# A change to a kernel

A Trainium2 kernel in raw Bass for eight cores. Each change is traced through the code before it is run; then its result is given, and at the end why.

## The inputs

The reference program's inputs, by name, type and shape, before any split over the cores:

~~~text
x: float32 [2, 2048, 512]
ctx_1024: float32 [2, 77, 512]
mask_SxS_ik1: int32 [2048, 2048]
mask_BxS2_ik0: int32 [2, 77]
L0_xattn_q_w: float32 [512, 512]
L0_xattn_q_b: float32 [512]
L0_xattn_k_w: float32 [512, 512]
L0_xattn_k_b: float32 [512]
L0_xattn_v_w: float32 [512, 512]
L0_xattn_v_b: float32 [512]
L0_xattn_o_w: float32 [512, 512]
L0_xattn_o_b: float32 [512]
L0_xattn_cq_w: float32 [512, 512]
L0_xattn_cq_b: float32 [512]
L0_xattn_ck_w: float32 [512, 512]
L0_xattn_ck_b: float32 [512]
L0_xattn_cv_w: float32 [512, 512]
L0_xattn_cv_b: float32 [512]
L0_xattn_co_w: float32 [512, 512]
L0_xattn_co_b: float32 [512]
L0_xattn_lin1_w: float32 [512, 2048]
L0_xattn_lin1_b: float32 [2048]
L0_xattn_lin2_w: float32 [2048, 512]
L0_xattn_lin2_b: float32 [512]
L0_xattn_ln1_g: float32 [512]
L0_xattn_ln1_b: float32 [512]
L0_xattn_ln2_g: float32 [512]
L0_xattn_ln2_b: float32 [512]
L0_xattn_ln3_g: float32 [512]
L0_xattn_ln3_b: float32 [512]
L1_xattn_Wq: float32 [512, 1024]
L1_xattn_bq: float32 [1024]
L1_xattn_Wk: float32 [512, 1024]
L1_xattn_bk: float32 [1024]
L1_xattn_Wv: float32 [512, 1024]
L1_xattn_bv: float32 [1024]
L1_xattn_Wo: float32 [1024, 512]
L1_xattn_bo: float32 [512]
L1_xattn_gamma: float32 [512]
L1_xattn_beta: float32 [512]
~~~

## The kernel

This version passes the check below. Parts that the changes do not touch are left out, as marked.

~~~python
from contextlib import ExitStack
import concourse.bass as bass
from concourse import mybir
F32 = mybir.dt.float32
F32R = mybir.dt.float32r
BF16 = mybir.dt.bfloat16
I32 = mybir.dt.int32
ALU = mybir.AluOpType
ACT = mybir.ActivationFunctionType
AX = mybir.AxisListType
CORES = 8
P = 128
B, S, D = 2, 2048, 512
SHARE = B * S // CORES
PER_BATCH = S // SHARE
T = SHARE // P
KC = D // P
KEYS = 512
NB = S // KEYS
KT = KEYS // P
WT = 3
WIN = WT * P
OPEN = S - WIN
# ... lines 24 to 30 left out
BANK = 512
UNIT = KC * BANK
KB = 1024
REGION_KB = 152
JH = P // HD0
# ... lines 36 to 42 stand in the diff
LAGS = 4, 9, 11, 12, 13, 15, 16
class Banks:
    def __init__(self, psum, ready, read):
        self.psum, self.ready, self.read = psum, ready, read
        self.at, self.fills, self.turn, self.last = {}, [0] * 8, 0, [None] * 8
    def plan(self, names, banks=None, wide=False):
        for i, name in enumerate(names):
            assert name not in self.at
            if banks is None:
                bank, self.turn = self.turn, (self.turn + 1) % 8
            else:
                bank = banks[i]
            taken = (bank, bank + 1) if wide else (bank,)
            earlier = sorted({self.last[b] for b in taken if self.last[b]})
            self.fills[bank] += 1
            self.at[name] = len(self.at), bank, self.fills[bank], earlier
            for b in taken:
                self.last[b] = bank, self.fills[bank]
# ... lines 61 to 75 left out
    def made(self, name):
        return self.at[name][0] + 1
# ... lines 78 to 83 left out
class Ring:
    def __init__(self, raw, halves, loaded, hi_done, split):
        self.raw, self.halves, self.loaded, self.hi_done, self.split = raw, halves, loaded, hi_done, split
        self.units, self.index, self.pieces, self.whole = [], {}, {}, [0, 0]
        self.n_split = 0
    def add(self, name, src, is_split, done, pieces=None):
        u = self.index[name] = len(self.units)
        if pieces:
            self.pieces[name] = pieces
        else:
            self.whole[u % 2] += 1
        self.units.append((src, self.n_split if is_split else None, done, self.whole[u % 2]))
        self.n_split += is_split
# ... lines 97 to 110 stand in the diff
        u = self.index[name]
        if u >= 2:
            _, s, done, _ = self.units[u - 2]
            if s is None:
# ... lines 115 to 117 left out
        sp.dma_start(self.raw[u % 2][:, :, :].rearrange("p c n -> p (c n)"), self.units[u][0]).then_inc(
            self.loaded[u % 2], 16)
    def round(self, eng, name, parts=range(KC), copy=False):
        u = self.index[name]
        s = self.units[u][1]
        if 0 in parts and s >= 2:
            eng.wait_ge(*[x for x in self.units if x[1] == s - 2][0][2])
        for c in parts:
            self.arrived(eng, name, c)
            hi, src = self.halves[s % 2][0][:, c, :], self.raw[u % 2][:, c, :]
            if copy:
                eng.tensor_copy(hi, src).then_inc(self.hi_done[s % 2], 1)
            else:
                eng.activation(hi, src, ACT.Copy).then_inc(self.hi_done[s % 2], 1)
    def rest(self, eng, name, parts=range(KC)):
        u = self.index[name]
        s = self.units[u][1]
        for c in parts:
            eng.wait_ge(self.hi_done[s % 2], self.split_value(s, c))
            eng.tensor_tensor(self.halves[s % 2][1][:, c, :], self.raw[u % 2][:, c, :],
                              self.halves[s % 2][0][:, c, :].bitcast(F32), ALU.subtract).then_inc(
                                  self.split[s % 2], 1)
    def wait_split(self, pe, name, c):
        s = self.units[self.index[name]][1]
        pe.wait_ge(self.split[s % 2], self.split_value(s, c))
    def all_split(self, name):
        s = self.units[self.index[name]][1]
# ... lines 145 to 147 left out
    def of(self, name):
        return self.halves[self.units[self.index[name]][1] % 2]
    def raw_of(self, name):
        return self.raw[self.index[name] % 2]
class Core:
    def __init__(self, nc, ctx, a, out):
# ... lines 154 to 156 left out
        psum = ctx.enter_context(nc.psum_tensor("psum", [P, 8, BANK], F32))
        self.banks = Banks(psum, self.sem("bank_ready"), [self.sem(f"bank{b}_read") for b in range(8)])
    def sem(self, name):
        return self.ctx.enter_context(self.nc.semaphore(name))
# ... lines 161 to 167 left out
    def at(self, name, kb, shape, dt=F32):
        return self.nc.alloc_sbuf_tensor_at(name, shape, dt, offset=self.region + int(kb * KB))
    def halves_at(self, name, kb, shape):
# ... lines 171 to 173 left out
        return [self.at(f"{name}_hi", kb, shape, F32R), self.at(f"{name}_lo", kb + size / KB, shape, F32R)]
def attention_order():
    for t in range(WT):
        for c in range(KC):
            yield "value", (t, c)
            if t == WT - 1 and c > 0:
# ... lines 180 to 190 left out
    yield "near", 11
    for s in range(SLOTS):
        yield "score", s
        j, r = divmod(s, WT * KC)
# ... lines 195 to 201 stand in the diff
                yield "weigh", (j - 1, 2)
                yield "sum", (j - 1, 0)
                yield "sum", (j - 1, 1)
            if r == 7:
# ... lines 206 to 219 left out
def cross_order(blocks, amid, ahead=0):
    pieces = 2 * blocks
    turn, weigh, product, total, norm, flip, flipped = LAGS
    late = ((("flipped", 0), flipped + pieces), *((("weigh", b), weigh + 2 * b) for b in range(blocks)),
            *((("out", p), product + p) for p in range(pieces)), (("sum", 0), total + pieces),
            (("norm", 0), norm + pieces), (("flip", 0), flip + pieces))
    for i in range(-ahead, 4 * T + flipped - 3 + pieces):
# ... lines 227 to 234 left out
class Setup:
    def __init__(self, k):
# ... lines 237 to 241 left out
        self.made = k.sem("constants_made")
        self.columns_in, self.context_in = k.sem("columns_in"), k.sem("context_in")
# ... lines 244 to 252 left out
    def tensor_warm(self, pe):
        pe.wait_ge(self.made, self.MADE)
        for n in range(WARM):
# ... lines 256 to 260 left out
COLUMN, COLUMNS = {}, 0
for _name, _n in (("q", 4), ("k", 4), ("cq", 4), ("ck", 4), ("lin1", 16), ("q1", 8), ("k1", 8)):
    COLUMN[_name] = COLUMNS
    COLUMNS += _n
# ... lines 265 to 273 stand in the diff
        self.mask_in = [k.sem(f"mask{b}_in") for b in range(NB)]
        self.row_in, self.first_in = k.sem("window_row_in"), k.sem("first_row_in")
        self.bias_made = k.sem("window_bias_made")
        self.seen, self.step = k.sem("mask_seen"), k.sem("choice_step")
    def sync_row(self, sp):
        sp.dma_start(self.row[:, :], self.k.a["mask_first"].unsqueeze(0)).then_inc(self.row_in, 16)
    def sync_first(self, sp):
        sp.dma_start(self.first[:, :], self.k.a["mask_first"].partition_broadcast(P)).then_inc(self.first_in, 16)
    def sync_mask(self, sp, b):
        sp.dma_start(self.mask[b][:, :, :].rearrange("p t n -> p (t n)"),
                     self.k.a["mask_blocks"][b * P:(b + 1) * P, :]).then_inc(self.mask_in[b], 16)
# ... lines 285 to 288 left out
    def vector_look(self, dve, b):
        dve.wait_ge(self.mask_in[b], 16)
        part = self.mask[b][:, :, :] if b < NB - 1 else self.mask[b][:, :, 0:KEYS - WIN]
        dve.tensor_reduce(self.least[:, b:b + 1], part, AX.XY, ALU.min, apply_absolute_value=True).then_inc(
            self.seen, 1)
    def vector_window(self, dve):
# ... lines 295 to 307 stand in the diff
                                 ALU.add).then_inc(self.step, 1)
        dve.wait_ge(self.step, 2)
        dve.scalar_tensor_tensor(self.bad[:, 0:1], self.least[:, NB + 1:NB + 2], 0.0, self.bad[:, 1:2],
                                 ALU.not_equal, ALU.add).then_inc(self.step, 1)
    def tensor(self, pe):
        banks = self.k.banks
# ... lines 314 to 319 left out
        banks = self.k.banks
# ... lines 321 to 324 left out
class Projections:
    def __init__(self, k, setup, choice):
        self.k, self.setup, self.choice = k, setup, choice
        self.x_raw = k.at("own_x_t", 84, [P, KC, SHARE])
        self.x = k.halves_at("own_xt", 92, [P, KC, SHARE])
        self.wx_raw = k.at("window_x", 120, [P, KC, WIN])
        self.wx = k.halves_at("window_xt", 108, [P, KC, WIN])
        self.nat = {"q": k.halves_at("query_chunks", 0, [P, KC, SHARE]), "k": k.halves_at("key_chunks", 120, [P, KC, WIN])}
        self.q = k.at("q_stack", 16, [P, JH, KC, SHARE], F32R)
# ... lines 334 to 340 stand in the diff
        self.q_hi, self.k_hi = k.sem("q_hi"), k.sem("k_hi")
        self.v_row_in = k.sem("v_row_in")
        self.rows_one = k.sem("stack_rows_one")
        self.stacks_in = [k.sem(f"stacks{j}_in") for j in range(JH)]
# ... lines 345 to 352 stand in the diff
        sp.dma_start(self.v_row[:, :], self.k.a["v_b"].partition_broadcast(P)).then_inc(self.v_row_in, 16)
    def evicted(self, sp, name):
        banks = self.k.banks
        for o in range(KC):
            sp.wait_ge(banks.read_of(f"{name}{o}"), banks.drained(f"{name}{o}"))
    def stack(self, sp, name, dst, parts, j):
        for part, h in enumerate(parts):
            sp.dma_start(dst[part * HD0:(part + 1) * HD0, j, :, :].bitcast(F32),
                         self.nat[name][h][j * HD0:(j + 1) * HD0, :, :].bitcast(F32)).then_inc(
                             self.stacks_in[j], 16)
    STACKED = 16 * 7
# ... lines 364 to 367 left out
    def sync_bias(self, sp, j):
        sp.wait_ge(self.rows_one, 2 * j + 2)
        sp.wait_ge(self.choice.bias_made, 1)
        sp.dma_start(self.keys[96:97, j, :, :].bitcast(F32),
                     self.choice.bias[:, :].unsqueeze(1).to_broadcast([1, KC, WIN])).then_inc(self.stacks_in[j], 16)
# ... lines 373 to 392 left out
    def tensor_v(self, pe, t, c):
# ... lines 394 to 396 left out
        if t == 0:
            k.ring.wait_split(pe, "v", c)
        last = product(pe, out, [h[:, c, t * P:(t + 1) * P] for h in self.wx], [h[:, c, :] for h in w],
                       c == 0, c == KC - 1)
# ... lines 401 to 408 stand in the diff
        act.wait_ge(k.banks.ready, k.banks.made(f"{name}{o}"))
        col = COLUMN[name] + o
        width = self.WIDTH[name]
# ... lines 412 to 424 left out
    def vector_x(self, dve, c):
        dve.wait_ge(self.x_hi, c + 1)
        dve.tensor_tensor(self.x[1][:, c, :], self.x_raw[:, c, :], self.x[0][:, c, :].bitcast(F32),
# ... lines 428 to 454 left out
class Context:
    def __init__(self, k, setup, name, heads, hd, k_units, v_units, kb, row_kb, raw_kb):
        self.k, self.setup, self.name, self.hd = k, setup, name, hd
        self.raw = {unit: k.at(f"{unit}_raw", kb8, [P, KC, BANK]) for unit, kb8 in raw_kb.items()}
        self.raw_in = {unit: k.sem(f"{unit}_raw_in") for unit in self.raw}
# ... lines 460 to 462 left out
        self.keys = k.at(f"{name}_keys", kb, [P, self.ng, CTX]) if kb else k.keep(f"{name}_keys", [P, self.ng, CTX])
        self.v = (k.at(f"{name}_values", kb + 2.5, [CTX, self.w]) if kb
                  else k.keep(f"{name}_values", [CTX, self.w]))
        self.row = k.at(f"{name}_v_row", row_kb, [CTX, self.w])
        self.row_in = k.sem(f"{name}_v_row_in")
    def sync(self, sp, unit):
        sp.dma_start(self.raw[unit][:, :, :].rearrange("p c n -> p (c n)"), self.k.a["weights"][WEIGHT[unit]]).then_inc(
            self.raw_in[unit], 16)
    def weights(self, pe, unit):
        if unit in self.raw:
            pe.wait_ge(self.raw_in[unit], 16)
            return self.raw[unit]
        self.k.ring.wait_raw(pe, unit)
        return self.k.ring.raw_of(unit)
    def plan_k(self, units=None, banks=None):
        self.k.banks.plan([f"{self.name}_k{u}" for u in units or range(len(self.k_units))], banks)
    def plan_v(self, units=None, banks=None):
        self.k.banks.plan([f"{self.name}_v{u}" for u in units or range(len(self.v_units))], banks)
    def tensor_k(self, pe, units=None):
# ... lines 482 to 496 left out
    def tensor_v(self, pe, units=None):
        for u in units or range(len(self.v_units)):
# ... lines 499 to 508 left out
    def vector_k(self, dve, units=None):
        banks = self.k.banks
        for u in units or range(len(self.k_units)):
# ... lines 512 to 518 left out
    def vector_v(self, dve):
        banks = self.k.banks
        dve.wait_ge(self.row_in, 16)
        for u in range(len(self.v_units)):
            name = f"{self.name}_v{u}"
            dve.wait_ge(banks.ready, banks.made(name))
            dve.tensor_tensor(self.v[:, u * BANK:(u + 1) * BANK], banks.bank(name)[0:CTX, :],
                              self.row[:, u * BANK:(u + 1) * BANK], ALU.add).then_inc(banks.read_of(name), 1)
class Attention:
    SCALE = float(HD0) ** -0.5
    def __init__(self, k, setup, proj, choice, context):
        self.k, self.setup, self.proj, self.choice, self.context = k, setup, proj, choice, context
        self.weights = [k.at(f"weights{c}", 84 + 8 * c, [P, KC, SHARE]) for c in range(WT)]
        self.both = k.at("weights_added", 108, [P, KC, SHARE])
        self.av, self.sums, self.spread = (
            k.at(n, kb, [P, SHARE]) for n, kb in (("weighed", 78), ("sum_rows", 80), ("inverse_spread", 82)))
        self.quotient = k.at("att_quotient", 116, [P, SHARE])
# ... lines 536 to 538 left out
        self.rows_in = [k.sem(f"most_rows{j}_in") for j in range(JH)]
        self.added, self.weighed = k.sem("weights_added"), k.sem("weighed")
        self.repeated = k.sem("inverse_repeated")
        self.hi_done, self.split = k.sem("att_hi"), k.sem("att_split")
        self.out = proj.nat["q"]
        banks = k.banks
        for what, n in attention_order():
            if what == "value" and n[1] == KC - 1:
                banks.plan([f"v{n[0]}"], [4 + n[0]])
            elif what == "key" and n == KC - 1:
                context.plan_k((0,), [7])
            elif what == "context_value" and n == KC - 1:
                context.plan_v((0,), [4])
# ... lines 552 to 558 stand in the diff
                banks.plan([f"av{n[0]}"], [6])
            elif what == "sum" and n[1] == (1 if n[0] < JH - 1 else WT - 1):
                banks.plan([f"sum{n[0]}"], [7 if n[0] < JH - 1 else 3])
            elif what == "turn":
                banks.plan([f"t{n}"], [7])
            elif what == "spread":
                banks.plan([f"i{n}"], [7])
                if n == JH - 1:
                    banks.read_twice(f"i{n}")
            elif what == "verdict":
                banks.plan(["verdict"], [0])
    def tensor(self, pe):
        banks, proj, ident = self.k.banks, self.proj, self.setup.ident
        for what, n in attention_order():
# ... lines 573 to 578 left out
            elif what == "near":
                j, r = divmod(n, KC * T // 2)
                if r == 0:
                    pe.wait_ge(proj.stacks_in[j], proj.STACKED)
# ... lines 583 to 585 left out
                for i in range(2):
                    o, qt = divmod(2 * r + i, T)
                    last = pe.matmul(out[:, i, 0:WIN], proj.q[0:BIASED_ROWS, j, o, qt * P:(qt + 1) * P],
# ... lines 589 to 597 left out
            elif what == "score":
                j, kt, o = n // (WT * KC), n // KC % WT, n % KC
                if kt == 0 and o == 0:
                    pe.wait_ge(self.rows_in[j], 16)
# ... lines 602 to 604 left out
            elif what == "weigh":
                j, kt = n
                out = banks.claim(pe, f"av{j}") if kt == 0 else banks.bank(f"av{j}")
                if j == 0 and kt == 0:
                    for t in range(WT):
                        pe.wait_ge(banks.read_of(f"v{t}"), banks.drained(f"v{t}"))
                self.wait_exp(pe, (j * WT + kt + 1) * KC - 1)
                for o in range(KC):
                    h = o * JH + j
                    last = pe.matmul(out[o * HD0:(o + 1) * HD0, :], proj.v[:, kt, h * HD0:(h + 1) * HD0],
                                     self.weights[kt][:, o, :], start=kt == 0, stop=kt == WT - 1)
                last.then_inc(*((self.weighed, 1) if kt < WT - 1 else (banks.ready, 1)))
            elif what == "sum":
# ... lines 618 to 620 left out
                if ends:
                    src = self.weights[part]
                    self.wait_exp(pe, (j * WT + part + 1) * KC - 1)
# ... lines 624 to 626 left out
                else:
                    src = self.weights[WT - 1]
                stop = part == (WT - 1 if ends else 1)
# ... lines 630 to 646 left out
            elif what == "verdict":
                self.choice.tensor(pe)
    def exp(self, act, n):
        banks = self.k.banks
        j, kt, o = n // (WT * KC), n // KC % WT, n % KC
        act.wait_ge(banks.ready, banks.made(f"s{n}"))
        if j > 0 and o == 0:
            if kt < WT - 1:
                act.wait_ge(self.weighed, (j - 1) * (WT - 1) + kt + 1)
# ... lines 656 to 660 left out
    def wait_exp(self, eng, n):
        for name in (f"s{n}", f"s{n - 1}"):
            eng.wait_ge(self.k.banks.read_of(name), self.k.banks.drained(name))
    def scalar_rows(self, act, j):
        banks = self.k.banks
        act.wait_ge(banks.ready, banks.made(f"m{j}"))
        if j >= 2:
            act.wait_ge(self.rows_in[j - 2], 16)
        act.activation(self.most_row[j % 2][:, :], banks.bank(f"m{j}")[0:KC * T, 0:P], ACT.Copy).then_inc(
            banks.read_of(f"m{j}"), 1)
    def scalar_send(self, act, j):
        banks = self.k.banks
        act.wait_ge(self.proj.rows_one, 2 * j + 2)
        act.wait_ge(banks.read_of(f"m{j}"), banks.drained(f"m{j}"))
        act.dma_start(self.proj.q[97:98, j, :, :].bitcast(F32).rearrange("a o n -> a (o n)"),
                      self.most_row[j % 2][:, :].bitcast(F32)).then_inc(self.rows_in[j], 16)
    def scalar_av(self, act, j):
        banks = self.k.banks
        act.wait_ge(banks.ready, banks.made(f"av{j}"))
        if j > 0:
            act.wait_ge(banks.read_of(f"i{j - 1}"), banks.drained(f"i{j - 1}"))
        act.activation(self.av[:, :], banks.bank(f"av{j}"), ACT.Copy).then_inc(banks.read_of(f"av{j}"), 1)
    def scalar_sums(self, act, j):
        banks = self.k.banks
        act.wait_ge(banks.ready, banks.made(f"sum{j}"))
        act.activation(self.sums[:, :], banks.bank(f"sum{j}"), ACT.Copy).then_inc(banks.read_of(f"sum{j}"), 1)
    def scalar_hi(self, act, j):
        banks = self.k.banks
        if j == 0:
            for i in range(JH):
                act.wait_ge(self.proj.stacks_in[i], self.proj.STACKED)
        if j < JH - 1:
# ... lines 693 to 695 left out
        for half in range(2):
            cols = slice(half * SHARE // 2, (half + 1) * SHARE // 2)
            act.wait_ge(banks.read_of(f"i{j}"), banks.drained(f"i{j}") + half)
            act.activation(self.out[0][:, j, cols], self.quotient[:, cols], ACT.Copy).then_inc(self.hi_done, 1)
    def vector_near(self, dve, n):
        banks = self.k.banks
        j, r = divmod(n, KC * T // 2)
        dve.wait_ge(banks.ready, banks.made(f"n{n}"))
        dve.tensor_reduce(self.most[j][:, 2 * r:2 * r + 2], banks.pair(f"n{n}")[:, :, 0:WIN], AX.X, ALU.max,
                          negate=True).then_inc(banks.read_of(f"n{n}"), 1)
    def vector_invert(self, dve, j):
        banks = self.k.banks
# ... lines 708 to 713 left out
    def vector_divide(self, dve, j):
        banks = self.k.banks
# ... lines 716 to 723 left out
        for half in range(2):
            cols = slice(half * SHARE // 2, (half + 1) * SHARE // 2)
            dve.tensor_tensor(self.quotient[:, cols], self.av[:, cols], banks.bank(f"i{j}")[:, cols],
                              ALU.mult).then_inc(banks.read_of(f"i{j}"), 1)
    def lo_last(self, dve):
        j = JH - 1
        for half in range(2):
            cols = slice(half * SHARE // 2, (half + 1) * SHARE // 2)
# ... lines 732 to 734 left out
    def lo(self, eng, j):
        eng.wait_ge(self.hi_done, j + 1)
        eng.tensor_tensor(self.out[1][:, j, :], self.quotient[:, :], self.out[0][:, j, :].bitcast(F32),
                          ALU.subtract).then_inc(self.split, 1)
    def gpsimd_add(self, pool, j, o):
        banks = self.k.banks
        self.wait_exp(pool, (j * WT + 1) * KC + o)
# ... lines 742 to 745 left out
class AllKeys:
    SCALE = Attention.SCALE
    def __init__(self, k, setup, proj):
        self.k, self.setup, self.out = k, setup, proj.nat["q"]
        self.keys, self.v = k.at("all_keys", 30, [P, KC, S]), k.at("all_values", 62, [P, S // P, D])
        self.q, self.w, self.x = (k.at(f"all_{n}", kb, [P, KC, BANK]) for n, kb in (("q", 94), ("w", 102), ("x", 110)))
        self.weights, self.mask = k.at("all_weights", 118, [P, S]), k.at("all_mask", 126, [P, NB, KEYS], I32)
        self.weights_t = k.at("all_weights_t", 134, [P, S // P, P])
        self.bias, self.v_row = k.at("all_mask_bias", 142, [P, S], BF16), k.at("all_v_row", 146, [P, D])
        self.lows, self.low, self.sum, self.inverse = (
            k.at(f"all_{n}", 148 + i / 16, [P, w])
            for i, (n, w) in enumerate((("lows", NB), ("low", 1), ("sum", 1), ("inverse", 1))))
        self.banks = Banks(k.banks.psum, k.sem("all_ready"), [k.sem(f"all_bank{b}_read") for b in range(8)])
        self.jobs = [("q", 0)] + [("k", b) for b in range(NB)] + [("v", b) for b in range(NB)]
        self.units = [(qt, o, j) for qt in range(T) for o in range(KC) for j in range(JH)]
# ... lines 761 to 764 left out
        self.w_in, self.x_in, self.row_in, self.mask_in = (k.sem(f"all_{n}_in") for n in ("w", "x", "v_row", "mask"))
        self.biased, self.lowest, self.exped, self.inverted, self.normed, self.hi_done = (
            k.sem(f"all_{n}") for n in ("mask_bias_made", "lowest", "exp_done", "inverted", "normed", "hi_done"))
    def sync(self, sp):
        banks, a = self.banks, self.k.a
        sp.dma_start(self.v_row[:, :], a["v_b"].partition_broadcast(P)).then_inc(self.row_in, 16)
        for n, (name, b) in enumerate(self.jobs):
# ... lines 772 to 777 left out
            sp.dma_start(self.x[:, :, :].rearrange("p c n -> p (c n)"), src).then_inc(self.x_in, 16)
        for t in range(T):
            if t > 0:
                sp.wait_ge(self.biased, t)
            sp.dma_start(self.mask[:, :, :], a["mask_blocks"].rearrange("(b p) n -> p b n", p=P)[
                :, :, t * KEYS:(t + 1) * KEYS]).then_inc(self.mask_in, 16)
    def tensor(self, pe):
        banks, ident = self.banks, self.setup.ident
        for n, (name, b) in enumerate(self.jobs):
            pe.wait_ge(self.w_in, 16 * ("qkv".index(name) + 1))
            pe.wait_ge(self.x_in, 16 * (n + 1))
# ... lines 789 to 798 left out
        for n, (qt, o, j) in enumerate(self.units):
            rows = slice(j * HD0, (j + 1) * HD0)
            for b in range(NB):
                pe.matmul(banks.claim(pe, f"s{n}_{b}"), self.q[rows, o, qt * P:(qt + 1) * P],
                          self.keys[rows, o, b * KEYS:(b + 1) * KEYS], start=True, stop=True).then_inc(
# ... lines 804 to 820 left out
        banks = self.banks
# ... lines 822 to 830 left out
        banks = self.banks
# ... lines 832 to 874 left out
class Tail:
    def __init__(self, k, setup, name, stream, rows, xt):
# ... lines 877 to 879 left out
        self.rows_in = k.sem(f"{name}_rows_in")
        self.biased, self.stats_done, self.var_done = (
            k.sem(f"{name}_{n}") for n in ("residual_biased", "stats_done", "variance_done"))
        self.rstd_steps, self.gained, self.normed = (
            k.sem(f"{name}_{n}") for n in ("rstd_steps", "gained", "normed"))
        self.hi_done = k.sem(f"{name}_xt_hi")
# ... lines 886 to 893 left out
    def sync_rows(self, sp):
        for row, src in zip(self.rows, ("bias", "gain", "shift")):
            sp.dma_start(row[:, :], self.k.a[f"{self.name}_{src}"].partition_broadcast(P)).then_inc(self.rows_in, 16)
    def pool_bias(self, pool, t, before=None):
        pool.wait_ge(self.rows_in, 48)
# ... lines 899 to 905 left out
        banks, x = self.k.banks, self.x[:, t, :]
# ... lines 907 to 930 left out
        banks = self.k.banks
# ... lines 932 to 937 left out
        banks = self.k.banks
# ... lines 939 to 942 left out
        banks = self.k.banks
# ... lines 944 to 955 left out
        banks = self.k.banks
        for t in tiles:
            pe.wait_ge(banks.read_of(self.xn(t)), banks.drained(self.xn(t)))
class Join:
    def __init__(self, k, att, tail):
        self.k, self.att, self.tail = k, att, tail
        tail.plan_ends()
    def tensor(self, pe):
        k, tail = self.k, self.tail
        w = k.ring.of("o")
        pe.wait_ge(self.att.split, JH + 1)
# ... lines 967 to 977 left out
class Cross:
    def __init__(self, k, setup, name, heads, hd, context, before, tail, q_units, o_units, q_kb, at, kd_kb, sc_kb,
                 pt_kb, small_kb, mask_kb=None, amid=None, filler=None):
        self.k, self.setup, self.name, self.hd, self.context = k, setup, name, hd, context
        self.before, self.tail, self.q_units, self.o_units, self.masked = before, tail, q_units, o_units, mask_kb is not None
# ... lines 983 to 988 left out
        self.att = at
# ... lines 990 to 995 left out
        self.zeroed, self.kd_hi, self.kd_split = (k.sem(f"{name}_kd_{n}") for n in ("zeroed", "hi", "split"))
        self.q_hi, self.maxed, self.negated, self.inverted, self.weighted, self.att_hi = (
            k.sem(f"{name}_{n}") for n in ("q_hi", "maxed", "negated", "inverted", "weighted", "att_hi"))
        if self.masked:
# ... lines 1000 to 1002 left out
            self.mask_in, self.mask_made = k.sem("context_mask_in"), k.sem("mask_row_made")
    def plan(self):
        banks = self.k.banks
        for o in range(self.ng):
            if o == 2:
                banks.plan([self.before.xn(T - 1)])
            banks.plan([f"{self.name}_q{o}_0"])
        for what, n in self.order():
            if what == "score":
                banks.plan([f"{self.name}_s{n}"], (n % 3,))
            elif what == "turn":
                banks.plan([f"{self.name}_p{n}"], (3 + n % 2,))
            elif what == "query":
                banks.plan([f"{self.name}_q{n}_1"], (5 + n % 3,))
            elif what == "key":
                self.filler.plan_k((n,), (6 + n,))
            elif what == "weigh":
                banks.plan([f"{self.name}_o{n[0]}{n[1]}"], (5,))
            elif what == "out" and n[1] == 2 * self.gb - 1:
                banks.plan([self.tail.y(n[0])], (6 + n[0] % 2,))
            elif what == "flip" and self.filler:
                t = n[0]
                if t == T - 2:
                    self.filler.plan_v((0, 1), (3, 4))
                if t < T - 1:
                    banks.plan([self.tail.xn(t)], (t,))
# ... lines 1029 to 1037 left out
        banks = self.k.banks
# ... lines 1039 to 1075 left out
    def tensor(self, pe):
        k, banks, name = self.k, self.k.banks, self.name
# ... lines 1078 to 1081 left out
        for what, n in self.order():
# ... lines 1083 to 1130 left out
            elif what == "out":
                t, piece = n
# ... lines 1133 to 1144 left out
        banks, name = self.k.banks, f"{self.name}_q{o}_{half}"
# ... lines 1146 to 1151 left out
        banks, name = self.k.banks, f"{self.name}_q{o}_{half}"
# ... lines 1153 to 1159 left out
        banks, name = self.k.banks, self.name
# ... lines 1161 to 1189 left out
    def vector(self, dve, between):
        banks, name = self.k.banks, self.name
# ... lines 1192 to 1194 left out
        for what, n in self.order(VECTOR_AHEAD):
# ... lines 1196 to 1218 left out
            elif what == "weigh":
# ... lines 1220 to 1222 left out
                dve.tensor_tensor(self.att[1][:, b * KC:(b + 1) * KC, cols], banks.bank(
                    f"{name}_o{t}{b}").rearrange("p (c q) -> p c q", q=P),
                    self.att[0][:, b * KC:(b + 1) * KC, cols].bitcast(F32), ALU.subtract).then_inc(
# ... lines 1226 to 1250 left out
class Feed:
    RING = 3
    def __init__(self, k, setup, before, tail):
        self.k, self.setup, self.before, self.tail = k, setup, before, tail
        self.h = k.halves_at("hidden", 62, [P, NF, SHARE])
        self.raw = k.at("hidden_raw", 126, [P, self.RING, SHARE])
        self.hi_done, self.split, self.used = k.sem("hidden_hi"), k.sem("hidden_split"), k.sem("lin2_used")
# ... lines 1258 to 1298 left out
    def scalar(self, act, f):
        banks = self.k.banks
        for o in range(f * KC, (f + 1) * KC):
# ... lines 1302 to 1306 left out
            act.activation(self.raw[:, o % self.RING, :], banks.bank(f"h{o}"), ACT.Relu, bias=bias).then_inc(
                banks.read_of(f"h{o}"), 1)
    def gpsimd(self, pool, between):
        banks = self.k.banks
        for o in range(NF):
# ... lines 1312 to 1314 left out
            pool.tensor_tensor(self.h[1][:, o, :], self.raw[:, o % self.RING, :], self.h[0][:, o, :].bitcast(F32),
                               ALU.subtract).then_inc(self.split, 1)
def build(nc, a, out):
    with ExitStack() as ctx:
        k = Core(nc, ctx, a, out)
        ready = k.banks.ready
        raw = [k.keep(f"weights_raw{s}", [P, KC, BANK]) for s in range(2)]
        halves = [[k.keep(f"weights_{h}{s}", [P, KC, BANK], F32R) for h in ("hi", "lo")] for s in range(2)]
        k.ring = Ring(raw, halves, *([k.sem(f"unit_{n}{s}") for s in range(2)] for n in ("loaded", "hi", "split")))
# ... lines 1324 to 1328 left out
        k.stream = k.at("stream", 16, [P, T, D])
        rows0, rows1 = ([k.at(f"rows{s}_{n}", kb + 2 * i, [P, D]) for i, n in enumerate(("bias", "gain", "shift"))]
                        for s, kb in enumerate((24, 37)))
        xt = k.halves_at("x_t", 46, [P, KC, SHARE])
# ... lines 1333 to 1335 left out
        banks = k.banks
        choice = Choice(k, setup)
        proj = Projections(k, setup, choice)
        att = Attention(k, setup, proj, choice, c0)
        everywhere = AllKeys(k, setup, proj)
        tail1 = Tail(k, setup, "ln1", k.stream, rows0, xt)
        join = Join(k, att, tail1)
        tail2 = Tail(k, setup, "ln2", k.stream, rows1, xt)
        cross = Cross(k, setup, "cross", H0, HD0, c0, tail1, tail2, ["cq"], ["co"], 62, att.out, 78, 88, 98, 114,
                      amid={1: (("key", 0),), 2: (("keyed", 0), ("key", 1)), 3: (("keyed", 1),),
                            **{4 + o: (("query", o),) for o in range(4)}}, filler=c1)
        cross.plan()
        tail3 = Tail(k, setup, "ln3", k.stream, rows0, xt)
        feed = Feed(k, setup, tail2, tail3)
        tail4 = Tail(k, setup, "ln4", k.stream, rows1, None)
        second = Cross(k, setup, "second", H1, HD1, c1, tail3, tail4, ["q1_0", "q1_1"], ["o1_0", "o1_1"], 62,
                       k.halves_at("second_att", 94, [P, 8, SHARE]), 132, 142, 0, 126, 43,
                       amid={o: (("query", o),) for o in range(8)})
        second.plan()
# ... lines 1355 to 1358 left out
        for name, split, done in (
                ("q", 1, until("q3")), ("k", 1, until("k3")), ("v", 1, until(f"v{WT - 1}")), ("o", 1, until(tail1.y(last_tile))), ("cq", 1, until("cross_q3_1")),
                ("k1_0", 0, until("c1_k0")), ("k1_1", 0, until("c1_k1")), ("co", 1, until(tail2.y(last_tile))),
                ("lin1_0", 1, until("h3")),
                *((f"lin1_{f}", 1, until(f"h{4 * f + 3}")) for f in range(1, 4)),
# ... lines 1364 to 1370 stand in the diff
        stored = k.sem("stored")
# ... lines 1372 to 1383 stand in the diff
                ring.load(sp, "v")
                c0.sync(sp, "ck")
                proj.evicted(sp, "q")
                for j in range(2):
                    proj.sync_q(sp, j)
                proj.evicted(sp, "k")
                proj.sync_k(sp, 0)
                proj.sync_bias(sp, 0)
                c0.sync(sp, "cv")
# ... lines 1393 to 1400 stand in the diff
                ring.load(sp, "o")
# ... lines 1402 to 1418 stand in the diff
            def _(pe):
                setup.tensor_warm(pe)
                proj.tensor_q(pe)
                proj.tensor_k(pe)
                att.tensor(pe)
            @block.scalar
            def _(act):
# ... lines 1426 to 1432 left out
                proj.scalar_k(act)
                att.scalar_rows(act, 0)
                att.scalar_send(act, 0)
# ... lines 1436 to 1446 stand in the diff
                        att.scalar_sums(act, j - 1)
                        att.scalar_av(act, j - 1)
                    if j > 1 and r == 1:
                        att.scalar_hi(act, j - 2)
                att.scalar_hi(act, JH - 2)
                att.scalar_sums(act, JH - 1)
                att.scalar_av(act, JH - 1)
                att.scalar_hi(act, JH - 1)
            @block.vector
            def _(dve):
                for c in range(KC):
                    proj.vector_x(dve, c)
                    ring.rest(dve, "q", (c,))
                proj.vector_wx(dve)
                ring.rest(dve, "k")
                choice.vector_bias(dve)
                proj.vector_q(dve)
                ring.rest(dve, "v")
# ... lines 1465 to 1467 left out
                for n in range(EARLY):
                    att.vector_near(dve, n)
# ... lines 1470 to 1475 left out
                for s in range(SLOTS):
                    j, r = divmod(s, WT * KC)
                    pair = EARLY + s // 3 * 2 + s % 3
                    if s % 3 < 2 and pair < PAIRS:
                        att.vector_near(dve, pair)
                    if j > 0:
                        if r == 8:
# ... lines 1483 to 1493 stand in the diff
                att.vector_divide(dve, JH - 1)
                att.lo_last(dve)
            @block.gpsimd
            def _(pool):
                setup.gpsimd(pool)
                for j in range(JH):
                    proj.gpsimd_rows(pool, j)
                for j in range(JH - 1):
                    for o in range(KC):
                        att.gpsimd_add(pool, j, o)
                    if j == 0:
                        ring.rest(pool, "o")
                    else:
                        att.lo(pool, j - 1)
                        ring.rest(pool, "cq", range(2 * j - 2, 2 * j))
                pool.wait_ge(stream_in, 16)
                for t in range(T):
                    tail1.pool_bias(pool, t)
                att.lo(pool, JH - 2)
        other = nc.values_load(choice.other[:, :], min_val=0, max_val=1)
        with nc.If(other):
# ... lines 1515 to 1527 left out
        with nc.Else():
            with nc.Block() as block:
                @block.gpsimd
                def _(pool):
                    pool.wait_ge(att.split, JH + 1)
        with nc.Block() as block:
            @block.sync
            def _(sp):
# ... lines 1536 to 1554 left out
                for t in range(T):
                    sp.wait_ge(tail4.normed, t + 1)
                    sp.dma_start(out[t * P:(t + 1) * P, :], k.stream[:, t, :]).then_inc(stored, 16)
# ... lines 1558 to 1656 left out
def kernel(**inputs):
# ... lines 1658 to 1664 left out
    units = []
# ... lines 1666 to 1682 left out
    shared.update(v_b=first["v_b"], cv_b=first["cv_b"], v1_b=second["bv"])
# ... lines 1684 to 1690 left out
    mask, context_mask = np.asarray(inputs["mask_SxS_ik1"]), np.asarray(inputs["mask_BxS2_ik0"])
    in_maps = []
    for core in range(CORES):
# ... lines 1694 to 1712 left out
~~~

## The check

Each version is built for the chip and then run in the instruction-level simulator with its race detector on. The run must end, and the outputs must be finite and agree with the reference within bounds. A version can fail by a data race, a semaphore race, a deadlock, NaN or inf, wrong values, a read of memory that it has not written, or a refusal by the build. The simulator fills memory that was never written with NaN and refuses most reads of bytes that still belong to an earlier tile. The race detector takes semaphore waits and drains, with what follows from them, as order. Queue order serves between TensorE's matmuls and transposes, except in the row-tile case below; on another engine it does not order a compute instruction's write after an earlier compute instruction's read, whatever the distance. It also counts as data races, when nothing orders them, two engines on one PSUM bank and 32-partition quadrant, reads included; two matmuls from different row tiles of one tiling mode into one bank and quadrant; and two Pool instructions in which different Q7 cores both read or both write the same 16 partitions, the cores being counted from each operand's start partition. A wait on an engine's compute instruction covers its earlier compute instructions. Most reads of SBUF or PSUM bytes last written under another tensor's name are refused, padding included.

## Change 1, to the kernel above

~~~diff
--- before.py
+++ after.py
@@ -36,7 +36,7 @@
 SLOTS = JH * WT * KC
 PAIRS = JH * KC * T // 2
 EARLY = 12
-WARM = 12
+WARM = 20
 ROWS, BIASED_ROWS = 98, 97
 VECTOR_AHEAD, SCALAR_AHEAD = 1, 0
 LAST_MOVES = 8
@@ -97,14 +97,17 @@
     def arrived(self, eng, name, c):
         u = self.index[name]
         if name in self.pieces:
-            if c % 2 == 0:
+            if len(self.pieces[name]) == KC:
+                eng.wait_ge(self.pieces[name][c], 16)
+            elif c % 2 == 0:
                 eng.wait_ge(self.pieces[name][c // 2], 16)
         elif c == 0:
             eng.wait_ge(self.loaded[u % 2], 16 * self.units[u][3])
-    def load_piece(self, sp, name, c):
-        u = self.index[name]
-        sp.dma_start(self.raw[u % 2][:, c:c + 2, :].rearrange("p c n -> p (c n)"),
-                     self.units[u][0][:, c * BANK:(c + 2) * BANK]).then_inc(self.pieces[name][c // 2], 16)
+    def load_piece(self, sp, name, piece):
+        u, n = self.index[name], KC // len(self.pieces[name])
+        c = piece * n
+        sp.dma_start(self.raw[u % 2][:, c:c + n, :].rearrange("p c n -> p (c n)"),
+                     self.units[u][0][:, c * BANK:(c + n) * BANK]).then_inc(self.pieces[name][piece], 16)
     def split_value(self, s, c):
         return 4 * (s // 2) + c + 1
     def load(self, sp, name):
@@ -195,7 +198,7 @@
         pair = EARLY + s // 3 * 2 + s % 3
         if s % 3 < 2 and pair < PAIRS:
             yield "near", pair
-        if r == 5 and j < JH - 1:
+        if r == 7 and j < JH - 1:
             yield "rows", j + 1
         if j > 0:
             if r == 3:
@@ -265,9 +268,9 @@
 class Choice:
     def __init__(self, k, setup):
         self.k, self.setup = k, setup
-        self.mask = [k.at(f"mask{b}", kb, [P, T, KEYS], I32) for b, kb in enumerate((120, 132, 140, 132))]
+        self.mask = [k.at(f"mask{b}", kb, [P, T, KEYS], I32) for b, kb in enumerate((132, 140, 120, 120))]
         self.first = k.at("first_row", 128, [P, WIN], I32)
-        self.differs = k.at("mask_differs", 120, [P, T, WIN])
+        self.differs = k.at("mask_differs", 16, [P, T, WIN])
         self.row, self.bias = k.at("window_row", 78, [1, WIN], I32), k.at("window_bias", 80, [1, WIN])
         self.least, self.bad = k.keep("least_mask", [P, NB + 2]), k.keep("bad", [P, 2])
         self.other = k.keep("other_mask", [1, 1], I32)
@@ -295,13 +298,14 @@
         dve.wait_ge(self.first_in, 16)
         dve.tensor_reduce(self.least[:, NB + 1:NB + 2], self.first[:, :], AX.X, ALU.min,
                           apply_absolute_value=True).then_inc(self.seen, 1)
-        dve.wait_ge(self.seen, 1)
         dve.tensor_tensor(self.differs[:, :, :], self.mask[NB - 1][:, :, KEYS - WIN:KEYS],
                           self.first[:, :].unsqueeze(1).to_broadcast([P, T, WIN]), ALU.not_equal).then_inc(self.seen, 1)
-        dve.wait_ge(self.seen, NB + 2)
+    COMPARED, WINDOW_SEEN, SEEN = 3, 4, NB + 3
+    def vector_differs(self, dve):
+        dve.wait_ge(self.seen, self.COMPARED)
         dve.tensor_reduce(self.least[:, NB:NB + 1], self.differs[:, :, :], AX.XY, ALU.max).then_inc(self.seen, 1)
     def vector_decide(self, dve):
-        dve.wait_ge(self.seen, NB + 3)
+        dve.wait_ge(self.seen, self.SEEN)
         dve.tensor_reduce(self.bad[:, 0:1], self.least[:, 0:NB], AX.X, ALU.min).then_inc(self.step, 1)
         dve.wait_ge(self.step, 1)
         dve.scalar_tensor_tensor(self.bad[:, 1:2], self.bad[:, 0:1], 0.0, self.least[:, NB:NB + 1], ALU.is_equal,
@@ -334,7 +338,7 @@
         self.keys = k.at("k_stack", 48, [P, JH, KC, WIN], F32R)
         self.v = k.at("v", 72, [P, WT, D])
         self.v_row = k.at("v_bias_row", 148, [P, D])
-        self.x_in = [k.sem(f"own_x{c}_in") for c in range(2)]
+        self.x_in = [k.sem(f"own_x{c}_in") for c in range(KC)]
         self.wx_in = k.sem("window_x_in")
         self.x_hi, self.x_split = k.sem("own_x_hi"), k.sem("own_x_split")
         self.wx_hi, self.wx_split = k.sem("window_x_hi"), k.sem("window_x_split")
@@ -345,8 +349,7 @@
         k.banks.plan([f"q{o}" for o in range(KC)] + [f"k{o}" for o in range(KC)])
     WIDTH = {"q": SHARE, "k": WIN}
     def sync_x(self, sp, c):
-        sp.dma_start(self.x_raw[:, c:c + 2, :].rearrange("p c n -> p (c n)"),
-                     self.k.a["x_t"][:, c * SHARE:(c + 2) * SHARE]).then_inc(self.x_in[c // 2], 16)
+        sp.dma_start(self.x_raw[:, c, :], self.k.a["x_t"][:, c * SHARE:(c + 1) * SHARE]).then_inc(self.x_in[c], 16)
     def sync_wx(self, sp):
         sp.dma_start(self.wx_raw[:, :, :].rearrange("p c n -> p (c n)"), self.k.a["x_window"]).then_inc(self.wx_in, 16)
     def sync_v_row(self, sp):
@@ -401,8 +404,7 @@
         if c == KC - 1:
             last.then_inc(k.banks.ready, 1)
     def scalar_x(self, act, c):
-        if c % 2 == 0:
-            act.wait_ge(self.x_in[c // 2], 16)
+        act.wait_ge(self.x_in[c], 16)
         act.activation(self.x[0][:, c, :], self.x_raw[:, c, :], ACT.Copy).then_inc(self.x_hi, 1)
     def scalar_chunk(self, act, name, hi_done, o):
         k = self.k
@@ -552,7 +554,7 @@
             elif what == "near":
                 banks.plan([f"n{n}"], [n % 2 * 2], wide=True)
             elif what == "rows":
-                banks.plan([f"m{n}"], [0])
+                banks.plan([f"m{n}"], [6])
             elif what == "score":
                 banks.plan([f"s{n}"], [4 + (n + 1) % 2])
             elif what == "weigh" and n[1] == WT - 1:
@@ -1364,7 +1366,7 @@
                 *((f"lin2_{f}", 1, (feed.used, f + 1) if f < 3 else until(tail3.y(last_tile))) for f in range(4)),
                 ("q1_0", 1, until("second_q3_1")), ("q1_1", 1, until("second_q7_1")),
                 ("o1_0", 1, until(tail4.y(last_tile))), ("o1_1", 1, until(tail4.y(last_tile)))):
-            pieces = [k.sem(f"{name}_piece{c}_in") for c in range(2)] if name in ("q", "k") else None
+            pieces = [k.sem(f"{name}_piece{c}_in") for c in range({"q": KC, "k": 2}[name])] if name in ("q", "k") else None
             k.ring.add(name, a["weights"][WEIGHT[name]], split, done, pieces)
         ring = k.ring
         stream_in = k.sem("stream_in")
@@ -1372,12 +1374,12 @@
         with nc.Block() as block:
             @block.sync
             def _(sp):
-                for c in (0, 2):
+                for c in range(KC):
                     proj.sync_x(sp, c)
                     ring.load_piece(sp, "q", c)
                 proj.sync_wx(sp)
-                for c in (0, 2):
-                    ring.load_piece(sp, "k", c)
+                for piece in range(2):
+                    ring.load_piece(sp, "k", piece)
                 setup.sync(sp)
                 choice.sync_row(sp)
                 proj.sync_v_row(sp)
@@ -1393,8 +1395,9 @@
                 sp.dma_start(c0.row[:, :], a["cv_b"].partition_broadcast(CTX)).then_inc(c0.row_in, 16)
                 proj.sync_k(sp, 1)
                 proj.sync_bias(sp, 1)
-                sp.wait_ge(att.rows_in[0], 16)
                 for j in range(2, JH):
+                    if j == JH - 1:
+                        sp.wait_ge(att.rows_in[0], 16)
                     proj.sync_q(sp, j)
                     proj.sync_k(sp, j)
                     proj.sync_bias(sp, j)
@@ -1402,17 +1405,17 @@
                 ring.load(sp, "cq")
                 for j in range(JH):
                     sp.wait_ge(proj.stacks_in[j], proj.STACKED)
+                choice.sync_mask(sp, 3)
+                choice.sync_first(sp)
                 sp.wait_ge(ready, banks.made("s0"))
                 choice.sync_mask(sp, 0)
-                choice.sync_first(sp)
                 choice.sync_mask(sp, 1)
-                choice.sync_mask(sp, 2)
-                sp.wait_ge(ready, banks.made(f"s{WT * KC - 1}"))
-                sp.dma_start(k.stream[:, :, :], a["x"].rearrange("(t p) n -> p t n", p=P)).then_inc(stream_in, 16)
                 sp.wait_ge(ready, banks.made(f"s{2 * WT * KC - 1}"))
                 tail1.sync_rows(sp)
-                sp.wait_ge(choice.seen, 2)
-                choice.sync_mask(sp, 3)
+                sp.wait_ge(choice.seen, Choice.COMPARED)
+                choice.sync_mask(sp, 2)
+                sp.wait_ge(choice.seen, Choice.WINDOW_SEEN)
+                sp.dma_start(k.stream[:, :, :], a["x"].rearrange("(t p) n -> p t n", p=P)).then_inc(stream_in, 16)
                 ring.load(sp, "k1_0")
                 ring.load(sp, "k1_1")
             @block.tensor
@@ -1436,11 +1439,11 @@
                 for s in range(SLOTS):
                     j, r = divmod(s, WT * KC)
                     att.exp(act, s)
-                    if j == 0 and r % 3 == 1:
+                    if j == 2 and r % 3 == 0:
                         ring.round(act, "o", (r // 3,))
-                    if j == 1 and r % 3 == 1:
+                    if j == 3 and r % 3 == 0:
                         ring.round(act, "cq", (r // 3,))
-                    if r == 5 and j < JH - 1:
+                    if r == 7 and j < JH - 1:
                         att.scalar_rows(act, j + 1)
                         att.scalar_send(act, j + 1)
                     if j > 0 and r == 5:
@@ -1483,11 +1486,14 @@
                             att.vector_invert(dve, j - 1)
                         if r == 11:
                             att.vector_divide(dve, j - 1)
-                    if s in (28, 29, 36, 38):
-                        choice.vector_look(dve, (28, 29, 36, 38).index(s))
-                    if s == 39:
+                    if s == 28:
+                        choice.vector_look(dve, NB - 1)
                         choice.vector_window(dve)
-                    if s == 40:
+                    if s == 33:
+                        choice.vector_differs(dve)
+                    if s in (36, 37, 40):
+                        choice.vector_look(dve, (36, 37, 40).index(s))
+                    if s == 41:
                         choice.vector_decide(dve)
                 choice.vector_other(dve)
                 att.vector_invert(dve, JH - 1)
~~~

### Trace

1. The diff in order.
- `WARM` 12 to 20: warm-up matmuls.
- `arrived`, `load_piece`: piece count follows the length of the semaphore list. "q" becomes four pieces, "k" stays at two.
- `attention_order`: "rows" moves from r == 5 to r == 7.
- `Choice`: masks at 132, 140, 120, 120; `differs` from 120 to 16.
- `vector_window` splits, with `vector_differs` and constants 3, 4, 7.
- `x_in`, `sync_x`, `scalar_x`: four semaphores, one per chunk.
- Bank of `m{n}` from 0 to 6.
- Sync: loops over pieces, the wait on `rows_in[0]` only before j = 3, mask 3 and `first` loaded first, stream loaded last.
- Scalar: rounds of "o" from j == 0 to j == 2, of "cq" from j == 1 to j == 3, at r % 3 == 0; rows at r == 7.
- Vector: looks at slots 28, 36, 37, 40, compare at 28, `vector_differs` at 33, decide at 41.

2. Sizes. SHARE = 512, T = 4, KC = 4, WT = 3, WIN = 384. `q_stack` runs from 16 to 48 KB at 8 KB per j, so JH = 4, SLOTS = 48, PAIRS = 32. The decide at slot 41 fits inside 48.

3. Pieces. For "q", n = 4 // 4 = 1: piece 3 loads chunk 3 and increments `pieces[3]`; `arrived` waits on `pieces[c]` for each c. For "k", n = 2: piece 1 loads chunks 2 and 3 and increments `pieces[1]`; `arrived` at c = 2 waits on `pieces[1]`. Each x chunk has its own semaphore, waited for at 16. These counts match.

4. Does `differs` at 16..22 KB overwrite a live `q_stack` j = 0? The Vector engine at slot 28 first runs near pair 12 + 18 + 1 = 31, whose wait on `ready` covers PE scores 0..11, the last readers of j = 0. The PE had itself waited for the DMAs that wrote those bytes. Ordered.

5. Counts of `seen`: the look at mask 3 gives 1, `first` 2, the compare 3 (COMPARED), `vector_differs` 4 (WINDOW_SEEN), three looks 7 (NB + 3). Mask 2 shares 120..128 KB with mask 3 and is loaded after 3, when both reads of mask 3 are over. The stream lands on 16..24 KB after 4, when `differs` has been read. All increments come from one in-order engine, so no wait is met by a wrong one.

6. Mask 3 and `first` at 120..129.5 KB now precede the wait for s0. The printed earlier tenants are `window_x` and `key_chunks` (120..132). The loop over `stacks_in[j]` to 112 = 16 * 7 covers every stack DMA that reads `key_chunks`. The masks at 132 and 140 keep the wait for s0. No printed conflict; the places of the raw context weights are not printed.

7. Bank 6 for `m{j+1}`: m1 follows m0 there, later ones follow `av{j-1}`. Scalar reads av at r == 5, before its `scalar_rows` at r == 7, so a claim that waits for the av read can be met. The near pairs of j = 1 end with pair 15, at slot 4 (12 + 2 + 1), ahead of slot 7. This one closes.

8. The moved rounds: who consumes "o"? The Pool block is printed whole and unchanged:
`for o in range(KC): att.gpsimd_add(pool, j, o)`, then `if j == 0: ring.rest(pool, "o")`, else `att.lo(pool, j - 1)` and `ring.rest(pool, "cq", range(2 * j - 2, 2 * j))`.
`rest` waits on `hi_done[s % 2] >= split_value(s, c)`. Split units q, k, v, o have s = 0, 1, 2, 3, so "o" uses `hi_done[1]` with values 4 * 1 + c + 1 = 5, 6, 7, 8. "k" gives the first four; only the rounds of "o" give the rest.

9. When do those come? `if j == 2 and r % 3 == 0: ring.round(act, "o", (r // 3,))` runs at slots 24, 27, 30, 33, for values 5, 6, 7, 8. In the old code they ran at slots 1, 4, 7, 10. Pool is therefore held in `rest(pool, "o")` after its j = 0 additions until Scalar passes slot 33. Its program order puts `gpsimd_add(pool, 1, 0..3)` after that.

10. Does anything before slot 33 need the j = 1 additions? Scalar at j = 2, r == 5 (slot 29) runs `att.scalar_sums(act, 1)`, which does `act.wait_ge(banks.ready, banks.made("sum1"))`. The PE makes sum1 from `("sum", (1, 0))` and `("sum", (1, 1))`, yielded inside j = 2 before the r == 7 branch. For j < JH - 1 only two parts are summed, where j = JH - 1 sums all three weight tiles. One of the two is the printed `src = self.weights[WT - 1]`; the other must carry tiles 0 and 1 added, that is `both`, for which the class has the semaphore `added`. The wait itself is in left-out lines 624 to 626.

11. Could the PE skip that wait? Then sum1 would read `both` before Pool wrote the j = 1 sum, and the passing version needs this cross-engine order too. On the printed structure (`added`, `gpsimd_add`, one `both` buffer reused for every j) the PE waits for Pool's j = 1 additions.

12. The cycle, by hand. Pool after j = 0 waits for `hi_done[1]` = 5. Scalar does exp 24 and round 0 (5), exp 27 and round 1 (6). Pool advances to chunk 2 and waits for 7. On the printed lines Scalar gets no further than exp 28, whose score the PE issues behind sum1. The PE waits in sum1 for Pool's j = 1 additions. Pool waits for 7, which Scalar issues only at slot 30. The engine queues are FIFO, per the Trainium skill's page on PSUM, so none of the three moves. If Scalar were let past slot 29, exp 33 would still need PE score 33, issued behind the same sum.

13. Is there another source of 7? `ring.round` for "o" stands once in the printed scalar block; "cq" is s = 4, on `hi_done[0]`. None. The same shape returns for "cq": Pool at j = 1 waits for chunk 0, now rounded at slot 36, ahead of the j = 2 additions that sum2 needs in j = 3, by slot 41. Chunk 1 comes at slot 39, so Pool would pass its first cq call there; its adds would still come late, but this second case need not close a cycle.

14. Weighing. Addresses, `seen` counts, pieces and bank 6 all close on printed lines. The circle Scalar slot 28, PE sum1, Pool `rest("o")` depends on no timing and is met on every schedule once the PE waits for `added`. The forecast is that the run stops with Scalar, PE and Pool waiting on each other around slot 29.

Verdict before the run: it deadlocks (chance of passing: 4 in 100).

### Result

The version failed with a data race.

~~~text
RaceCondition: Single-core race (core 0)
WRITE(sum_rows_125) without proper synchronization with prior op READ(window_bias_102) that updates stacks3_in to 112, but this WRITE only waited on stacks3_in >= 0. The prior op is SDMA packets on HWDGE queue of SP (qSPDynamicHW) engines 0,1,2,3 (#46 on engine 0).
Prior Instruction I-248 :  SP DMACopy wait:S[window_bias_made]>=1 out=[dt.float32@k_stack_117_set+594432:[[6144, 1], [384, 4], [1, 384]]] in=[dt.float32@window_bias_102_set:[[384, 1], [0, 4], [1, 384]]] queue=qSPDynamicHW mode=Copy oob_is_err=True cce_op=AluOpType.bypass single_packet=False ant_dge_precooked=False  update:S[stacks3_in]+=16
Current Instruction I-992 : ACT Activation wait:S[bank_ready]>=56 out=[dt.float32@sum_rows_125_set:[[512, 128], [1, 512]]] in=[dt.float32@psum_set+3584:[[4096, 128], [1, 512]], 0, 1, 0] func=ActivationFunctionType.Copy  update:S[bank7_read]++1
~~~

## Trying a fix

The message: Scalar's write of `sum_rows`, at 80 KB, is not ordered after the read of `window_bias`, also at 80 KB, by `sync_bias(sp, 3)`. Scalar waited only for `bank_ready` 56; `stacks3_in` 112 belongs to the read. SP issues `ring.load(sp, "o")` behind that read; within a ring a later packet's write follows an earlier packet's read, so a wait for "o" covers it. That wait stood at slot 1, before `scalar_sums(act, 0)` at slot 17. `if j == 2 and r % 3 == 0` moved it to slot 24. The same move likely makes the deadlock of steps 8 to 12, and the "cq" line holds Pool's j = 2 additions until slot 39. Restoring j gives the wait before slot 17 and the rounds before the work that needs Pool's later additions, while an extra wait alone cures only the race.

~~~diff
--- before.py
+++ after.py
@@ -1440,7 +1440,7 @@
                     j, r = divmod(s, WT * KC)
                     att.exp(act, s)
-                    if j == 2 and r % 3 == 0:
+                    if j == 0 and r % 3 == 0:
                         ring.round(act, "o", (r // 3,))
-                    if j == 3 and r % 3 == 0:
+                    if j == 1 and r % 3 == 0:
                         ring.round(act, "cq", (r // 3,))
                     if r == 7 and j < JH - 1:
~~~

Scalar now waits for "o" at slot 0, ahead of the write at slot 17, and rounds "o" at slots 0, 3, 6, 9 and "cq" at 12, 15, 18, 21. Pool finds both before the additions that later sums need. The new phase r % 3 == 0 stays, clear of the rows at r == 7. The load of "o" needs only `rows_in[0]`, sent before slot 0. The risk left is a second fault after slot 17, in bank 6 or the moved masks, whose orders rest partly on left-out lines. Chance of passing: 83 in 100.

The patched version passed the check.

The run confirms that with both j tests restored nothing more is reported; it does not test the "cq" line alone or show that the circle existed, and the patched version was not run on a chip. The patch cures the fault and gives up the later slots of the rounds. The forecast's "needs only `rows_in[0]`" is false: `sync_bias` before the load also waits for `rows_one` and `bias_made`. The deadlock rests on left-out lines, as the cause's "likely" says.

## Why change 1 failed

The deciding rule is that a compute instruction's write must be ordered after an earlier DMA read of the same bytes on SP's queue by waits, its own, an earlier one of its engine or one passed on through another engine. It comes from the check's race detector. Before the change the wait in `arrived`, met in the first round of "o" at slot 1, was that cover, though it was written for other bytes. PE waits for `stacks_in[3]` only at pair 24, slot 18, too late for sum0; its waits for `[0]`, `[1]` and `[2]`, the last at slot 6, cover only the earlier bias reads.

The rule of the likely second fault: a wait placed in a queue ahead of work that its own supplier needs before it can supply closes a circle on every schedule.

On a chip a late DMA would copy softmax sums into `k_stack`. Nothing orders the pair, so harm is possible; not run.

The trace in hindsight. Step 8 asked only "who consumes "o"?". It never listed what the moved `ring.round` made Scalar wait for, though `arrived` prints `eng.wait_ge(self.loaded[u % 2], ...)`. Steps 4 to 6 compared addresses only for buffers whose own lines moved, so 80 KB was never visited. Listing Scalar's writes between slots 1 and 24 would have met `sum_rows` at slot 17 and its older tenant `window_bias`.

Step 14 said that the addresses close on printed lines, which was too wide: step 6 had left some tenants open. Its forecast of a deadlock named the wrong failure.

The circle of steps 8 to 13 is likely real, but no run showed it: as traced it needs slot 28, and the race stands at slot 17. The PE's wait for Pool's sum was inferred. Steps 10 to 13 also did not ask who rewrites what Pool's additions read. They appear to read weight tiles 0 and 1, which `exp` of the next j rewrites from slots 24 and 36 on, so `exp` probably waits for those additions too, on left-out lines. The circle would then close at slot 24, and the "cq" rounds at slots 36 and 39 could close one as well. The patched version does not have the circle, as the rounds of "o" end at slot 9 and those of "cq" at slot 21, and neither waits for a later addition of Pool on the printed lines.

To carry over. When work that waits for a DMA load moves later on an engine, list the earlier DMAs on that queue which the wait also covered, and check each write of that engine between the old and the new place against the buffers they read.
